# A change to a kernel

A Trainium2 kernel in Tile. Each change is traced through the code before it is run; then its result is given, and at the end why.

## The inputs

The reference program's inputs, by name, type and shape:

~~~text
x: float32 [32, 112, 512]
ctx_2048: float32 [32, 375, 512]
mask_BxS2_bf1: bool [32, 375]
L0_xattn_Wq: float32 [512, 512]
L0_xattn_Wk: float32 [512, 512]
L0_xattn_Wv: float32 [512, 512]
L0_xattn_Wo: float32 [512, 512]
L0_xattn_ln_gamma: float32 [512]
L0_xattn_ln_beta: float32 [512]
L0_xattn_gate: float32 [1]
~~~

## The kernel

This version passes the check below.

~~~python
import heapq
import math
from contextlib import ExitStack
import concourse.bass as bass
import concourse.tile as tile
from concourse import mybir
from concourse.masks import make_identity
from concourse._compat import with_exitstack
F32 = mybir.dt.float32
F32R = mybir.dt.float32r
F16 = mybir.dt.float16
U32 = mybir.dt.uint32
AF = mybir.ActivationFunctionType
ALU = mybir.AluOpType
AX = mybir.AxisListType
PSUM = bass.MemoryType.PSUM
G = 4
H = 16
HD = 32
KT = 4
NC3 = 3
CP = 125
NAT = 6
CW = 126
NS = NC3 * CW
KP = NS + 2
VP = 2 * HD + 2
BIG = 32768.0
EXP_MASK = 0x7F800000
LOG_TOP = 12.0 * math.log(2.0)
EPS = 1e-5
SQRT_D = math.sqrt(512.0)
@with_exitstack
def xattn_kernel(
    ctx: ExitStack,
    tc: tile.TileContext,
    x: bass.AP,
    cx: bass.AP,
    mask: bass.AP,
    wq: bass.AP,
    wk: bass.AP,
    wv: bass.AP,
    wo: bass.AP,
    gamma: bass.AP,
    beta: bass.AP,
    gate: bass.AP,
    out: bass.AP,
):
    nc = tc.nc
    B, NQ, D = x.shape
    NG = B // G
    GQ = G * NQ
    AW = GQ + 16
    keep = ctx.enter_context(tc.tile_pool(name="keep", bufs=1))
    ps_pj = ctx.enter_context(tc.tile_pool(name="ps_pj", bufs=3, space=PSUM))
    ps_qk = ctx.enter_context(tc.tile_pool(name="ps_qk", bufs=2, space=PSUM))
    ps_mx = ctx.enter_context(tc.tile_pool(name="ps_mx", bufs=2, space=PSUM))
    ps_av = ctx.enter_context(tc.tile_pool(name="ps_av", bufs=1, space=PSUM))
    def kt(shape, dt, name):
        return keep.tile(shape, dt, name=name, tag=name)
    seq = [0]
    queue = []
    clock = [0.0]
    def put(pos, fn, *a):
        seq[0] += 1
        heapq.heappush(queue, (pos, seq[0], fn, a))
    def later(delay, fn, *a):
        put(clock[0] + delay, fn, *a)
    def drain():
        while queue:
            pos, _, fn, a = heapq.heappop(queue)
            clock[0] = pos
            fn(*a)
    def nm(s):
        seq[0] += 1
        return f"{s}_{seq[0]}"
    def bank():
        return ps_pj.tile([128, 512], F32, name=nm("pj"), tag="pj")
    ident = kt([128, 128], F32, "ident")
    wT = {}
    for w in "kvqo":
        wT[w] = (kt([128, KT, D], F32R, f"w{w}h"), kt([128, KT, D], F32R, f"w{w}l"))
    bk = kt([128, KT], F32, "bk")
    bv = kt([128, KT], F32, "bv")
    qmx = kt([128, 1], F32, "qmx")
    tg = kt([128, 1], F32, "tg")
    mbias = kt([128, NC3, B], F32, "mbias")
    mrow = kt([B, KP], F16, "mrow")
    kst_all = kt([128, 2, H, KP], F16, "kst")
    qst_all = kt([128, 3, H, NQ], F16, "qst")
    vct_all = kt([128, 2, NC3, H, VP], F16, "vct")
    at_all = kt([128, 2, NAT, AW], F16, "at")
    kst = [kst_all[:, i] for i in range(2)]
    qst = [qst_all[:, i] for i in range(3)]
    vct = [vct_all[:, i] for i in range(2)]
    ath = [at_all[:, 0, i] for i in range(NAT)]
    atl = [at_all[:, 1, i] for i in range(NAT)]
    aTh = kt([128, KT, NC3, CW], F32R, "aTh")
    aTl = kt([128, KT, NC3, CW], F32R, "aTl")
    khi = kt([128, KT, KP], F16, "khi")
    klo = kt([128, KT, KP], F16, "klo")
    x_pool = ctx.enter_context(tc.tile_pool(name="x_pool", bufs=1))
    cx_pool = ctx.enter_context(tc.tile_pool(name="cx_pool", bufs=2))
    def load_ctx(b):
        t = cx_pool.tile([128, NC3, D], F32, name=nm("cx"), tag="cx")
        src = cx[b].rearrange("(p c) f -> p c f", c=NC3)
        nc.sync.dma_start(out=t[0:112], in_=src[0:112])
        nc.sync.dma_start(out=t[112:CP], in_=src[112:CP])
        return t
    st = {}
    def load_next(b):
        st["cx", b] = load_ctx(b)
    w_pool = ctx.enter_context(tc.tile_pool(name="w_pool", bufs=2))
    xt_pool = ctx.enter_context(tc.tile_pool(name="xt_pool", bufs=1))
    q_pool = ctx.enter_context(tc.tile_pool(name="q_pool", bufs=2))
    mhalf = kt([128, NC3], F32, "mhalf")
    half = kt([128, KT], F32, "half")
    def ln(b, gap=1.2, lag=2.0):
        t = st["cx", b]
        s6 = w_pool.tile([128, NC3, 6], F32, name=nm("s6"), tag="s6")
        mv = w_pool.tile([128, NC3, 2], F32, name=nm("mv"), tag="mv")
        rs = w_pool.tile([128, NC3], F32, name=nm("rs"), tag="rs")
        ve = w_pool.tile([128, NC3], F32, name=nm("ve"), tag="ve")
        def stats(c):
            ins = nc.vector.bn_stats(out=s6[:CP, c], in_=t[:CP, c])
            if b in (1, 2):
                tc.keep_in_program_order(ins)
            nc.vector.bn_aggr(out=mv[:CP, c], in_=s6[:CP, c])
        def rstd():
            nc.gpsimd.tensor_scalar(out=ve[:CP], in0=mv[:CP, :, 1], scalar1=EPS, scalar2=None, op0=ALU.add)
            nc.gpsimd.tensor_tensor(rs[:CP], ve[:CP], mhalf[:CP], op=ALU.pow)
        def norm(c):
            nc.vector.tensor_scalar(
                out=t[:CP, c],
                in0=t[:CP, c],
                scalar1=mv[:CP, c, 0:1],
                scalar2=rs[:CP, c : c + 1],
                op0=ALU.subtract,
                op1=ALU.mult,
            )
        for c in range(NC3):
            later(gap * c, stats, c)
            later(gap * (c + 3) + lag, norm, c)
        later(gap * 2 + 0.1, rstd)
    def t_chunk(b, c):
        t = st["cx", b]
        p = bank()
        for k in range(KT):
            nc.tensor.transpose(p[:, 128 * k : 128 * k + CP], t[:CP, c, 128 * k : 128 * k + 128], ident[:CP, :CP])
        pv = p.rearrange("p (k s) -> p k s", k=KT)[:, :, 0:CP]
        hi, lo = aTh[:, :, c, 0:CP], aTl[:, :, c, 0:CP]
        later(0.5, lambda: nc.scalar.copy(hi, pv))
        later(1.3, lambda: nc.vector.tensor_tensor(lo, pv, hi, op=ALU.subtract))
    def split3(p, lhs, rhs, data_left=True):
        pairs = ((0, 0), (0, 1), (1, 0)) if data_left else ((0, 0), (1, 0), (0, 1))
        fns = []
        for i, (a, b) in enumerate(pairs):
            for k in range(KT):
                first, last = i == 0 and k == 0, i == 2 and k == KT - 1
                fns.append((lhs(a, k), rhs(b, k), first, last))
        for l, r, f, s in fns:
            nc.tensor.matmul(p, l, r, start=f, stop=s)
    def k_proj(b, m):
        p = bank()
        a = (aTh, aTl)
        split3(
            p[:, :NS],
            lambda i, k: wT["k"][i][:, k, 128 * m : 128 * m + 128],
            lambda i, k: a[i][:, k].rearrange("p c s -> p (c s)"),
            data_left=False,
        )
        pv, hi, lo, bi = p[:, :NS], khi[:, m, 0:NS], klo[:, m, 0:NS], bk[:, m : m + 1]
        later(2.0, lambda: nc.scalar.activation(hi, pv, AF.Identity, bias=bi))
        later(
            2.8,
            lambda: nc.vector.scalar_tensor_tensor(
                out=lo, in0=pv, scalar=bi, in1=hi, op0=ALU.add, op1=ALU.subtract
            ),
        )
    def q_load(g):
        t = x_pool.tile([128, G, D], F32, name=nm("x"), tag="x")
        nc.sync.dma_start(out=t[:NQ], in_=x[G * g : G * g + G].rearrange("b q f -> q b f"))
        st["x", g] = t
    def over(t, off, n=KT):
        d = "a b c d"[: 2 * len(t.shape) - 3]
        f = t.rearrange(f"p {d} -> p ({d})")
        return f[:, off : off + 2 * n * D].bitcast(F32).rearrange("p (m i) -> p m i", m=n)
    nat = {
        "k": over(qst_all, 0),
        "q": over(kst_all, H * KP),
        "v": over(vct_all, 2 * NC3 * H * VP - 2 * KT * D),
        "o": over(at_all, 0),
    }
    def load_perm(t, w):
        for j in range(4):
            nc.sync.dma_start(
                out=t[32 * j : 32 * j + 32],
                in_=w[128 * j : 128 * j + 128].rearrange("(m d) i -> d m i", d=HD),
            )
    def load_nat(t, w):
        nc.sync.dma_start(out=t, in_=w.rearrange("(m p) i -> p m i", p=128))
    def spread_max(dst, col):
        p = bank()
        n = col.shape[0]
        nc.tensor.matmul(p[:, :n], col.broadcast_to([n, 128]), ident[:n, :n], start=True, stop=True)
        later(0.5, lambda: nc.vector.tensor_reduce(out=dst, in_=p[:, :n], axis=AX.X, op=ALU.max))
    def pow2(dst, src):
        nc.vector.tensor_scalar(
            out=dst.bitcast(U32), in0=src.bitcast(U32), scalar1=EXP_MASK, scalar2=None, op0=ALU.bitwise_and
        )
    def k_stack(b, j):
        t = kst[b % 2]
        if j == 0:
            nc.sync.dma_start(out=t[96:97], in_=mrow[b : b + 1].unsqueeze(1).broadcast_to([1, H, KP]))
        for r, s in ((0, khi), (64, khi), (32, klo)):
            nc.sync.dma_start(out=t[r : r + 32, 4 * j : 4 * j + 4], in_=s[32 * j : 32 * j + 32])
    def v_proj(b, c):
        p = bank()
        a = (aTh, aTl)
        split3(
            p[:CP],
            lambda i, k: a[i][:, k, c, 0:CP],
            lambda i, k: wT["v"][i][:, k],
        )
        v = vct[b % 2]
        pv = p[:CP].rearrange("p (h d) -> p h d", h=H)
        hi, lo = v[:CP, c, :, 0:HD], v[:CP, c, :, HD + 1 : VP - 1]
        later(2.7, lambda: nc.scalar.copy(hi, pv))
        later(3.5, lambda: nc.vector.tensor_tensor(lo, pv, hi, op=ALU.subtract))
    def q_scale(g, norm=False):
        t = st["x", g]
        ax = w_pool.tile([128, G + 1], F32, name=nm("ax"), tag="ax")
        d = q_pool.tile([128, 1], F32, name=nm("d"), tag="d")
        sc = q_pool.tile([128, 1], F32, name=nm("sc"), tag="sc", bufs=3)
        def top(i):
            if norm:
                sq = ps_qk.tile([128, D], F32, name=nm("sq"), tag="qk")
                nc.scalar.activation(sq[:NQ], t[:NQ, i], AF.Square, accum_out=ax[:NQ, i : i + 1])
                return
            nc.vector.tensor_reduce(
                out=ax[:NQ, i : i + 1], in_=t[:NQ, i], axis=AX.X, op=ALU.max, apply_absolute_value=True
            )
        def tops():
            nc.vector.tensor_reduce(out=ax[:NQ, G : G + 1], in_=ax[:NQ, 0:G], axis=AX.X, op=ALU.max)
            spread_max(d, ax[:NQ, G : G + 1])
        def fin():
            if norm:
                nc.gpsimd.tensor_tensor(d, d, half[:, 0:1], op=ALU.pow)
                nc.vector.tensor_scalar(out=d, in0=d, scalar1=1.0 / SQRT_D, scalar2=None, op0=ALU.mult)
            nc.vector.tensor_scalar(out=d, in0=d, scalar1=qmx, scalar2=1e-30, op0=ALU.mult, op1=ALU.max)
            pow2(sc, d)
            nc.vector.tensor_scalar(out=d, in0=sc, scalar1=1.0 / 1024.0, scalar2=None, op0=ALU.mult)
            nc.vector.reciprocal(d, d)
            nc.vector.tensor_scalar(
                out=sc, in0=sc, scalar1=1.0 / (1024.0 * math.sqrt(HD)), scalar2=None, op0=ALU.mult
            )
        for i in range(G):
            later(0.6 * i, top, i)
        later(2.5, tops)
        later(3.4, fin)
        st["d", g] = d
        st["sc", g] = sc
        st["xT", g] = tuple(xt_pool.tile([128, KT, GQ], F32R, name=nm("xT"), tag=f"xT{i}") for i in range(2))
        st["q", g] = tuple(q_pool.tile([128, G, KT, NQ], F16, name=nm("q"), tag=f"q{i}") for i in range(2))
    def q_trans(g, k):
        t = st["x", g]
        hi, lo = st["xT", g]
        p = bank()
        for i in range(G):
            nc.tensor.transpose(
                p[:, NQ * i : NQ * i + NQ], t[:NQ, i, 128 * k : 128 * k + 128], ident[:NQ, :NQ]
            )
        later(0.5, lambda: nc.scalar.copy(hi[:, k], p[:, :GQ]))
        later(1.3, lambda: nc.vector.tensor_tensor(lo[:, k], p[:, :GQ], hi[:, k], op=ALU.subtract))
    def q_proj(g, m):
        p = bank()
        xT = st["xT", g]
        split3(
            p[:, :GQ],
            lambda i, k: wT["q"][i][:, k, 128 * m : 128 * m + 128],
            lambda i, k: xT[i][:, k],
            data_left=False,
        )
        hi, lo = st["q", g]
        d = st["d", g]
        pv = p[:, :GQ].rearrange("p (b q) -> p b q", b=G)
        later(2.4, lambda: nc.scalar.activation(hi[:, :, m], pv, AF.Copy, scale=d))
        later(
            3.2,
            lambda: nc.vector.scalar_tensor_tensor(
                out=lo[:, :, m], in0=pv, scalar=d, in1=hi[:, :, m], op0=ALU.mult, op1=ALU.subtract
            ),
        )
    def q_stack(b):
        g, i = divmod(b, G)
        hi, lo = st["q", g]
        t = qst[b % 3]
        for r, s in ((0, hi), (32, hi), (64, lo)):
            for j in range(4):
                nc.sync.dma_start(out=t[r : r + 32, 4 * j : 4 * j + 4], in_=s[32 * j : 32 * j + 32, i])
    def max_head(b, h):
        if h == 0:
            st["M", b] = w_pool.tile([128, H], F32, name=nm("M"), tag="M")
        p = ps_mx.tile([128, 512], F32, name=nm("mx"), tag="mx")
        nc.tensor.matmul(p[:NQ, :NS], qst[b % 3][:97, h], kst[b % 2][:97, h, 0:NS], start=True, stop=True)
        m = st["M", b][:NQ, h : h + 1]
        later(0.3, lambda: nc.vector.tensor_reduce(out=m, in_=p[:NQ, :NS], axis=AX.X, op=ALU.max))
    def max_rows(b):
        p = bank()
        nc.tensor.transpose(p[:H, :NQ], st["M", b][:NQ], ident[:NQ, :NQ])
        mm = w_pool.tile([H, 2, NQ], F16, name=nm("mm"), tag="mm")
        t = qst[b % 3]
        def rows():
            nc.vector.tensor_scalar(out=mm[:, 0], in0=p[:H, :NQ], scalar1=-1.0 / BIG, scalar2=None, op0=ALU.mult)
            nc.vector.scalar_tensor_tensor(
                out=mm[:, 1], in0=mm[:, 0], scalar=-BIG, in1=p[:H, :NQ], op0=ALU.mult, op1=ALU.subtract
            )
            for r in range(2):
                nc.sync.dma_start(out=t[97 + r : 98 + r], in_=mm[:, r])
        later(0.3, rows)
    def at_slot(b, g, c):
        return (3 * (4 * b + g) + c) % NAT
    def qk(b, g, c):
        p = ps_qk.tile([128, 512], F32, name=nm("qk"), tag="qk")
        k, q = kst[b % 2], qst[b % 3]
        for i in range(4):
            h = 4 * g + i
            nc.tensor.matmul(
                p[:, NQ * i : NQ * i + NQ], k[:99, h, CW * c : CW * c + 128], q[:99, h], start=True, stop=True
            )
        s = at_slot(b, g, c)
        e = e_pool.tile([128, D], F32, name=nm("e"), tag="e")
        sc = st["sc", b // G][:CP]
        bi = mbias[:CP, c, b : b + 1]
        hi, lo = ath[s][:CP, :GQ], atl[s][:CP, :GQ]
        later(0.3, lambda: nc.scalar.activation(e[:CP, :GQ], p[:CP, :GQ], AF.Exp, bias=bi, scale=sc))
        later(0.9, lambda: nc.scalar.activation(hi, p[:CP, :GQ], AF.Exp, bias=bi, scale=sc))
        later(1.7, lambda: nc.gpsimd.tensor_tensor(lo, e[:CP, :GQ], hi, op=ALU.subtract))
    def av(b, g):
        if g == 0:
            st["o", b] = o_pool.tile([128, H, HD], F32, name=nm("o"), tag="o")
        p = ps_av.tile([128, 4, VP], F32, name=nm("av"), tag="av")
        v = vct[b % 2]
        for i in range(4):
            h = 4 * g + i
            for c in range(NC3):
                s = at_slot(b, g, c)
                nc.tensor.matmul(
                    p[:, i, 0 : VP - 1], ath[s][:CP, NQ * i : NQ * i + 128], v[:CP, c, h, 0 : VP - 1],
                    start=c == 0, stop=False, skip_group_check=True,
                )
            for c in range(NC3):
                s = at_slot(b, g, c)
                nc.tensor.matmul(
                    p[:, i, 0 : HD + 1], atl[s][:CP, NQ * i : NQ * i + 128], v[:CP, c, h, 0 : HD + 1],
                    start=False, stop=c == 2, skip_group_check=True,
                )
        t = w_pool.tile([128, 4, HD], F32, name=nm("t"), tag="t")
        u = w_pool.tile([128, 4, HD], F32, name=nm("u"), tag="u", bufs=1)
        r = w_pool.tile([128, 4, 1], F32, name=nm("r"), tag="r")
        o = st["o", b][:NQ, 4 * g : 4 * g + 4]
        def evac():
            nc.vector.reciprocal(r[:NQ], p[:NQ, :, HD : HD + 1])
            nc.vector.tensor_tensor(u[:NQ], p[:NQ, :, 0:HD], t[:NQ], op=ALU.add)
            nc.vector.tensor_tensor(o, u[:NQ], r[:NQ].broadcast_to([NQ, 4, HD]), op=ALU.mult)
        later(0.8, lambda: nc.scalar.copy(t[:NQ], p[:NQ, :, HD + 1 : VP - 1]))
        later(1.3, evac)
    def o_trans(b):
        xf = w_pool.tile([128, D], F32, name=nm("xf"), tag="xf")
        nc.sync.dma_start(out=xf[:NQ], in_=x[b])
        st["xf", b] = xf
        p = bank()
        o = st["o", b].rearrange("p h d -> p (h d)")
        for k in range(KT):
            nc.tensor.transpose(p[:, NQ * k : NQ * k + NQ], o[:NQ, 128 * k : 128 * k + 128], ident[:NQ, :NQ])
        oT = tuple(o_pool.tile([128, KT, NQ], F32R, name=nm("oT"), tag=f"oT{i}") for i in range(2))
        st["oT", b] = oT
        def his():
            for k in range(KT):
                nc.scalar.activation(oT[0][:, k], p[:, NQ * k : NQ * k + NQ], AF.Identity, bias=bv[:, k : k + 1])
        def los():
            for k in range(KT):
                nc.vector.scalar_tensor_tensor(
                    out=oT[1][:, k],
                    in0=p[:, NQ * k : NQ * k + NQ],
                    scalar=bv[:, k : k + 1],
                    in1=oT[0][:, k],
                    op0=ALU.add,
                    op1=ALU.subtract,
                )
        later(0.5, his)
        later(1.6, los)
    def o_proj(b):
        p = bank()
        oT = st["oT", b]
        split3(p[:NQ], lambda i, k: oT[i][:, k], lambda i, k: wT["o"][i][:, k])
        xf = st["xf", b]
        def fin():
            nc.vector.scalar_tensor_tensor(
                out=xf[:NQ], in0=p[:NQ], scalar=tg[:NQ], in1=xf[:NQ], op0=ALU.mult, op1=ALU.add
            )
            nc.sync.dma_start(out=out[b], in_=xf[:NQ])
        later(2.8, fin)
    e_pool = ctx.enter_context(tc.tile_pool(name="e_pool", bufs=3))
    with tc.tile_pool(name="prep", bufs=1) as prep:
        bb = over(at_all, 2 * KT * D, 1)[:, 0]
        g4 = prep.tile([2 * KT, 128], F32, name="g4")
        gT = prep.tile([128, 2 * KT], F32, name="gT")
        gmx = prep.tile([128, 1], F32, name="gmx")
        mk = prep.tile([B, CP * NC3], mybir.dt.uint8, name="mk")
        mf = prep.tile([B, NC3, CW], F32, name="mf")
        gt = prep.tile([128, 1], F32, name="gt")
        rbig = prep.tile([1, KP], F16, name="rbig")
        rone = prep.tile([1, KP], F16, name="rone")
        def small(name, n=KT):
            return prep.tile([128, n], F32, name=name)
        ss = {w: small(f"ss_{w}") for w in "kqv"}
        rn = {w: small(f"rn_{w}") for w in "kqv"}
        up = {w: small(f"up_{w}") for w in "kv"}
        dn = {w: small(f"dn_{w}") for w in "kv"}
        gm = small("gm", 1)
        bm = small("bm", 1)
        ones = small("ones", 1)
        sb = small("sb")
        bias = {"k": bk, "v": bv}
        def norm_a(w, m, sq):
            nc.scalar.activation(sq, nat[w][:, m], AF.Square, accum_out=ss[w][:, m : m + 1])
        def norm_v(w, m, sq):
            nc.vector.scalar_tensor_tensor(
                out=sq, in0=nat[w][:, m], scalar=1.0, in1=nat[w][:, m], op0=ALU.mult, op1=ALU.mult,
                accum_out=ss[w][:, m : m + 1],
            )
        def norms(w):
            nc.gpsimd.tensor_scalar(out=ss[w], in0=ss[w], scalar1=1e-30, scalar2=None, op0=ALU.max)
            nc.gpsimd.tensor_tensor(rn[w], ss[w], half, op=ALU.pow)
        def dot(w, m):
            t = e_pool.tile([128, D], F32, name=nm("dot"), tag="e")
            nc.gpsimd.tensor_tensor(t, nat[w][:, m], bb, op=ALU.mult)
            later(
                1.5,
                lambda: nc.scalar.activation(t, t, AF.Copy, accum_out=bias[w][:, m : m + 1]),
            )
        def factors(w):
            nc.vector.tensor_scalar(out=rn[w], in0=rn[w], scalar1=gmx, scalar2=1e-30, op0=ALU.mult, op1=ALU.max)
            pow2(dn[w], rn[w])
            nc.vector.tensor_scalar(out=dn[w], in0=dn[w], scalar1=1.0 / 1024.0, scalar2=None, op0=ALU.mult)
            nc.vector.reciprocal(up[w], dn[w])
        def scale_v(w, m, by):
            nc.vector.tensor_scalar(
                out=nat[w][:, m], in0=nat[w][:, m], scalar1=by[:, m : m + 1], scalar2=None, op0=ALU.mult
            )
        def scale_a(w, m, by):
            nc.scalar.activation(nat[w][:, m], nat[w][:, m], AF.Copy, scale=by[:, m : m + 1])
        def turn_raw(w, k, rows):
            hi, lo = wT[w][0][:, k], wT[w][1][:, k]
            p = bank()
            for m in range(KT):
                nc.tensor.transpose(p[:, 128 * m : 128 * m + 128], nat[w][:, m, 128 * k : 128 * k + 128], ident)
            s = rows[:, k : k + 1]
            t = e_pool.tile([128, D], F32, name=nm("raw"), tag="e")
            later(0.5, lambda: nc.scalar.activation(t, p, AF.Copy, scale=s))
            later(1.0, lambda: nc.scalar.activation(hi, p, AF.Copy, scale=s))
            later(1.6, lambda: nc.gpsimd.tensor_tensor(lo, t, hi, op=ALU.subtract))
        def turn(w, k, rows=None):
            hi, lo = wT[w][0][:, k], wT[w][1][:, k]
            p = bank()
            for m in range(KT):
                nc.tensor.transpose(p[:, 128 * m : 128 * m + 128], nat[w][:, m, 128 * k : 128 * k + 128], ident)
            if rows is None:
                later(0.5, lambda: nc.scalar.copy(hi, p))
                later(1.1, lambda: nc.vector.tensor_tensor(lo, p, hi, op=ALU.subtract))
            else:
                s = rows[:, k : k + 1]
                later(0.5, lambda: nc.scalar.activation(hi, p, AF.Copy, scale=s))
                later(
                    1.1,
                    lambda: nc.vector.scalar_tensor_tensor(
                        out=lo, in0=p, scalar=s, in1=hi, op0=ALU.mult, op1=ALU.subtract
                    ),
                )
        def gamma_cols():
            p = bank()
            nc.tensor.transpose(p[:, : 2 * KT], g4, ident[: 2 * KT, : 2 * KT])
            nc.vector.tensor_copy(gT, p[:, : 2 * KT])
            nc.vector.tensor_reduce(out=gm, in_=gT[:, :KT], axis=AX.X, op=ALU.max, apply_absolute_value=True)
            nc.vector.scalar_tensor_tensor(
                out=sb, in0=gT[:, KT:], scalar=1.0, in1=gT[:, KT:], op0=ALU.mult, op1=ALU.mult, accum_out=bm
            )
            q = bank()
            nc.tensor.matmul(q[:, :128], gm.broadcast_to([128, 128]), ident, start=True, stop=True)
            nc.tensor.matmul(q[:, 128:129], bm.broadcast_to([128, 128]), ones, start=True, stop=True)
            def total():
                nc.vector.tensor_reduce(out=gmx, in_=q[:, :128], axis=AX.X, op=ALU.max)
                nc.vector.tensor_scalar(out=bm, in0=q[:, 128:129], scalar1=1e-30, scalar2=None, op0=ALU.max)
                nc.gpsimd.tensor_tensor(bm, bm, half[:, 0:1], op=ALU.pow)
                nc.vector.scalar_tensor_tensor(
                    out=gmx, in0=gmx, scalar=SQRT_D, in1=bm, op0=ALU.mult, op1=ALU.add
                )
            later(0.5, total)
        def q_bound():
            nc.vector.tensor_reduce(out=qmx, in_=rn["q"], axis=AX.X, op=ALU.max)
            spread_max(qmx, qmx)
            later(0.6, lambda: nc.vector.tensor_scalar(out=qmx, in0=qmx, scalar1=SQRT_D, scalar2=None, op0=ALU.mult))
        def masks():
            nc.vector.memset(mf, 0.0)
            nc.vector.tensor_copy(mf[:, :, 0:CP], mk.rearrange("b (p c) -> b c p", c=NC3))
            nc.vector.memset(mrow, 0.0)
            nc.vector.tensor_scalar(
                out=mrow[:, 0:NS].rearrange("b (c p) -> b c p", c=NC3),
                in0=mf,
                scalar1=BIG,
                scalar2=-BIG,
                op0=ALU.mult,
                op1=ALU.add,
            )
            p = bank()
            for c in range(NC3):
                nc.tensor.transpose(p[:CW, c * B : c * B + B], mf[:, c], ident[:B, :B])
            nc.vector.tensor_scalar(
                out=mbias[:CW],
                in0=p[:CW, : NC3 * B].rearrange("p (c b) -> p c b", c=NC3),
                scalar1=1e30,
                scalar2=-1e30,
                op0=ALU.mult,
                op1=ALU.add,
            )
            nc.vector.tensor_scalar(out=mbias[:CW], in0=mbias[:CW], scalar1=LOG_TOP, scalar2=None, op0=ALU.add)
        def const_rows():
            for t in qst:
                nc.sync.dma_start(out=t[96:97], in_=rbig[:, 0:NQ].unsqueeze(1).broadcast_to([1, H, NQ]))
            for t in kst:
                nc.sync.dma_start(out=t[97:98], in_=rbig.unsqueeze(1).broadcast_to([1, H, KP]))
                nc.sync.dma_start(out=t[98:99], in_=rone.unsqueeze(1).broadcast_to([1, H, KP]))
        def pads():
            nc.gpsimd.memset(khi[:, :, NS:KP], 0.0)
            nc.gpsimd.memset(klo[:, :, NS:KP], 0.0)
            nc.gpsimd.memset(vct_all[:, :, :, :, HD : HD + 1], 1.0)
        with tc.manual_schedule():
            make_identity(nc, ident)
            nc.gpsimd.memset(half, 0.5)
            nc.gpsimd.memset(ones, 1.0)
            nc.gpsimd.memset(mhalf, -0.5)
            nc.gpsimd.memset(aTh[:, :, :, CP:CW].bitcast(F32), 0.0)
            nc.gpsimd.memset(aTl[:, :, :, CP:CW].bitcast(F32), 0.0)
            nc.gpsimd.memset(rbig, BIG)
            nc.gpsimd.memset(rone, 1.0)
            nc.scalar.activation(tg, half[:, 0:1], AF.Exp)
            nc.sync.dma_start(out=g4[:KT], in_=gamma.rearrange("(k p) -> k p", p=128))
            nc.sync.dma_start(out=g4[KT:], in_=beta.rearrange("(k p) -> k p", p=128))
            load_perm(nat["k"], wk)
            load_next(0)
            nc.sync.dma_start(out=bb, in_=beta.partition_broadcast(128))
            load_perm(nat["q"], wq)
            q_load(0)
            nc.sync.dma_start(out=mk, in_=mask)
            nc.sync.dma_start(out=gt, in_=gate.partition_broadcast(128))
            load_nat(nat["v"], wv)
            if B > 1:
                load_next(1)
            load_nat(nat["o"], wo)
            sq = [ps_qk.tile([128, D], F32, name=nm("sq"), tag="qk") for _ in range(2)]
            put(3.5, gamma_cols)
            put(5.0, norm_a, "k", 0, sq[0])
            put(5.6, norm_a, "k", 1, sq[0])
            put(5.0, norm_v, "k", 2, sq[1])
            put(5.6, norm_v, "k", 3, sq[1])
            put(6.5, norms, "k")
            put(7.0, ln, 0, 0.6, 0.8)
            put(8.9, factors, "k")
            put(9.0, scale_v, "k", 0, up["k"])
            put(9.0, scale_a, "k", 1, up["k"])
            put(9.1, scale_v, "k", 2, up["k"])
            put(9.1, scale_a, "k", 3, up["k"])
            for k in range(KT):
                put(10.5 + 0.5 * k, turn, "k", k, gT)
                put(12.2 + 0.6 * k, dot, "k", k)
            for c in range(NC3):
                put(11.2 + 0.6 * c, t_chunk, 0, c)
            drain()
        put(16.9, lambda: nc.vector.tensor_tensor(bk, bk, up["k"], op=ALU.mult))
        for m in range(KT):
            put(15.5 + 1.92 * m, k_proj, 0, m)
            put(15.5 + 0.4 * m, scale_v, "q", m, dn["k"])
            put(15.9 + 0.6 * m, norm_a, "q", m, sq[0])
        put(18.4, norms, "q")
        put(20.0, q_bound)
        put(17.5, q_scale, 0, True)
        for k in range(KT):
            put(18.7 + 1.0 * k, turn, "q", k)
        for k in range(KT):
            put(21.7 + 0.4 * k, q_trans, 0, k)
        for m in range(KT):
            put(24.4 + 2.3 * m, q_proj, 0, m)
            put(22.0 + 0.6 * m, dot, "v", m)
            put(22.0 + 0.6 * m, norm_a, "v", m, sq[1])
        put(24.5, norms, "v")
        put(26.0, factors, "v")
        for m in range(KT):
            put(26.5 + 0.4 * m, scale_v, "v", m, up["v"])
        put(28.2, lambda: nc.vector.tensor_tensor(bv, bv, up["v"], op=ALU.mult))
        for k in range(KT):
            put(28.8 + 0.8 * k, turn, "v", k, gT)
        put(32.0, pads)
        put(23.0, const_rows)
        put(34.0, masks)
        put(34.0, lambda: nc.scalar.activation(tg, gt, AF.Tanh))
        for k in range(KT):
            put(36.0 + 0.5 * k, turn_raw, "o", k, dn["v"])
        put(38.0, lambda: nc.gpsimd.memset(at_all[:, :, :, GQ:AW], 0.0))
        drain()
    o_pool = ctx.enter_context(tc.tile_pool(name="o_pool", bufs=1))
    if NG > 1:
        q_load(1)
    if B > 2:
        load_next(2)
    L = 30.4
    for t in range(B):
        z = t * L
        if t:
            for m in range(KT):
                put(z + 2.57 * m, k_proj, t, m)
        for j in range(4):
            put(z + 12.0 + 2.0 * j, k_stack, t, j)
        put(z + 1.0, q_stack, t)
        for c in range(NC3):
            put(z + 10.3 + 4.1 * c, v_proj, t, c)
            if t + 1 < B:
                put(z + 13.8 + 4.1 * c, t_chunk, t + 1, c)
        for h in range(H):
            put(z + 17.0 + 1.55 * h, max_head, t, h)
        put(z + 42.2, max_rows, t)
        if t + 1 < B:
            put(z + 3.0, ln, t + 1)
        if t + 3 < B:
            put(z + 23.0, load_next, t + 3)
        g, r = divmod(t, G)
        g += 1
        if g < NG:
            if r == 0:
                put(z + 0.3, q_scale, g)
                for k in range(KT):
                    put(z + 2.58 + 2.57 * k, q_trans, g, k)
            if r == 1 and g + 1 < NG:
                put(z + 23.1, q_load, g + 1)
            put(z + 26.3, q_proj, g, r)
        for hg in range(4):
            for c in range(NC3):
                put(z + 46.0 + 2.0 * (3 * hg + c), qk, t, hg, c)
            put(z + 46.0 + 6.0 * hg + 7.6, av, t, hg)
        put(z + 2 * L + 15.0, o_trans, t)
        put(z + 2 * L + 22.8, o_proj, t)
    drain()
_INS = (
    "x",
    "ctx_2048",
    "mask_BxS2_bf1",
    "L0_xattn_Wq",
    "L0_xattn_Wk",
    "L0_xattn_Wv",
    "L0_xattn_Wo",
    "L0_xattn_ln_gamma",
    "L0_xattn_ln_beta",
    "L0_xattn_gate",
)
def kernel(**inputs):
    import numpy as _np
    import concourse.bacc as _bacc
    from concourse.bass_utils import run_bass_kernel_spmd as _run
    nc = _bacc.Bacc("TRN2", target_bir_lowering=False, num_devices=1)
    arrays, args = {}, []
    for name in _INS:
        a = _np.ascontiguousarray(inputs[name])
        if a.dtype == _np.bool_:
            a = a.view(_np.uint8)
        arrays[f"in_{name}_dram"] = a
        args.append(nc.dram_tensor(f"in_{name}_dram", a.shape, mybir.dt.from_np(a.dtype), kind="ExternalInput").ap())
    shape = tuple(inputs["x"].shape)
    args.append(nc.dram_tensor("out_0_dram", shape, F32, kind="ExternalOutput").ap())
    with tile.TileContext(nc, schedule_with_timeline_sim=True) as tc:
        xattn_kernel(tc, *args)
    r = _run(nc, [arrays], core_ids=[0])
    return r.results[0]["out_0_dram"]
~~~

## The check

Each version is built for the chip and then run in the instruction-level simulator with its race detector on. The run must end, and the outputs must be finite and agree with the reference within bounds. A version can fail by a data race, a semaphore race, a deadlock, NaN or inf, wrong values, a read of memory that it has not written, or a refusal by the build. The simulator fills memory that was never written with NaN and refuses most reads of bytes that still belong to an earlier tile. Tile gives a tile its slot at its first write; tiles of one tag take their slots in the order in which the code first writes them, while other ready work may be reordered; a deadlock over slots is found when the kernel is built.

## Change 1, to the kernel above

~~~diff
--- before.py
+++ after.py
@@ -227,16 +227,12 @@
         hi, lo = v[:CP, c, :, 0:HD], v[:CP, c, :, HD + 1 : VP - 1]
         later(2.7, lambda: nc.scalar.copy(hi, pv))
         later(3.5, lambda: nc.vector.tensor_tensor(lo, pv, hi, op=ALU.subtract))
-    def q_scale(g, norm=False):
+    def q_scale(g, lag=2.5):
         t = st["x", g]
         ax = w_pool.tile([128, G + 1], F32, name=nm("ax"), tag="ax")
         d = q_pool.tile([128, 1], F32, name=nm("d"), tag="d")
         sc = q_pool.tile([128, 1], F32, name=nm("sc"), tag="sc", bufs=3)
         def top(i):
-            if norm:
-                sq = ps_qk.tile([128, D], F32, name=nm("sq"), tag="qk")
-                nc.scalar.activation(sq[:NQ], t[:NQ, i], AF.Square, accum_out=ax[:NQ, i : i + 1])
-                return
             nc.vector.tensor_reduce(
                 out=ax[:NQ, i : i + 1], in_=t[:NQ, i], axis=AX.X, op=ALU.max, apply_absolute_value=True
             )
@@ -244,9 +240,6 @@
             nc.vector.tensor_reduce(out=ax[:NQ, G : G + 1], in_=ax[:NQ, 0:G], axis=AX.X, op=ALU.max)
             spread_max(d, ax[:NQ, G : G + 1])
         def fin():
-            if norm:
-                nc.gpsimd.tensor_tensor(d, d, half[:, 0:1], op=ALU.pow)
-                nc.vector.tensor_scalar(out=d, in0=d, scalar1=1.0 / SQRT_D, scalar2=None, op0=ALU.mult)
             nc.vector.tensor_scalar(out=d, in0=d, scalar1=qmx, scalar2=1e-30, op0=ALU.mult, op1=ALU.max)
             pow2(sc, d)
             nc.vector.tensor_scalar(out=d, in0=sc, scalar1=1.0 / 1024.0, scalar2=None, op0=ALU.mult)
@@ -256,8 +249,8 @@
             )
         for i in range(G):
             later(0.6 * i, top, i)
-        later(2.5, tops)
-        later(3.4, fin)
+        later(lag, tops)
+        later(lag + 0.9, fin)
         st["d", g] = d
         st["sc", g] = sc
         st["xT", g] = tuple(xt_pool.tile([128, KT, GQ], F32R, name=nm("xT"), tag=f"xT{i}") for i in range(2))
@@ -436,9 +429,11 @@
         def dot(w, m):
             t = e_pool.tile([128, D], F32, name=nm("dot"), tag="e")
             nc.gpsimd.tensor_tensor(t, nat[w][:, m], bb, op=ALU.mult)
-            later(
-                1.5,
-                lambda: nc.scalar.activation(t, t, AF.Copy, accum_out=bias[w][:, m : m + 1]),
+            later(4.0, lambda: nc.scalar.activation(t, t, AF.Copy, accum_out=bias[w][:, m : m + 1]))
+        def dot_v(w, m):
+            nc.vector.scalar_tensor_tensor(
+                out=sq[1], in0=nat[w][:, m], scalar=1.0, in1=bb, op0=ALU.mult, op1=ALU.mult,
+                accum_out=bias[w][:, m : m + 1],
             )
         def factors(w):
             nc.vector.tensor_scalar(out=rn[w], in0=rn[w], scalar1=gmx, scalar2=1e-30, op0=ALU.mult, op1=ALU.max)
@@ -547,8 +542,8 @@
             nc.scalar.activation(tg, half[:, 0:1], AF.Exp)
             nc.sync.dma_start(out=g4[:KT], in_=gamma.rearrange("(k p) -> k p", p=128))
             nc.sync.dma_start(out=g4[KT:], in_=beta.rearrange("(k p) -> k p", p=128))
+            load_next(0)
             load_perm(nat["k"], wk)
-            load_next(0)
             nc.sync.dma_start(out=bb, in_=beta.partition_broadcast(128))
             load_perm(nat["q"], wq)
             q_load(0)
@@ -559,54 +554,65 @@
                 load_next(1)
             load_nat(nat["o"], wo)
             sq = [ps_qk.tile([128, D], F32, name=nm("sq"), tag="qk") for _ in range(2)]
+            def warm(n):
+                p = ps_mx.tile([128, 512], F32, name=nm("warm"), tag="mx")
+                for _ in range(n):
+                    nc.tensor.matmul(p[:, :128], ident, ident, start=True, stop=True)
             put(3.5, gamma_cols)
-            put(5.0, norm_a, "k", 0, sq[0])
-            put(5.6, norm_a, "k", 1, sq[0])
-            put(5.0, norm_v, "k", 2, sq[1])
-            put(5.6, norm_v, "k", 3, sq[1])
-            put(6.5, norms, "k")
-            put(7.0, ln, 0, 0.6, 0.8)
-            put(8.9, factors, "k")
-            put(9.0, scale_v, "k", 0, up["k"])
-            put(9.0, scale_a, "k", 1, up["k"])
-            put(9.1, scale_v, "k", 2, up["k"])
-            put(9.1, scale_a, "k", 3, up["k"])
+            put(5.0, ln, 0, 0.7, 1.2)
+            put(5.1, warm, 12)
+            for m in range(3):
+                put(8.7 + 0.65 * m, norm_a, "k", m, sq[0])
+            put(9.7, norm_v, "k", 3, sq[1])
+            put(10.8, norms, "k")
+            for m in range(3):
+                put(10.3 + 0.6 * m, dot_v, "k", m)
+            put(12.1, factors, "k")
+            put(12.7, scale_v, "k", 0, up["k"])
+            put(12.7, scale_a, "k", 1, up["k"])
+            put(13.1, scale_v, "k", 2, up["k"])
+            put(13.3, scale_a, "k", 3, up["k"])
+            for c in range(NC3):
+                put(10.4 + 0.5 * c, t_chunk, 0, c)
+            put(12.4, warm, 6)
             for k in range(KT):
-                put(10.5 + 0.5 * k, turn, "k", k, gT)
-                put(12.2 + 0.6 * k, dot, "k", k)
-            for c in range(NC3):
-                put(11.2 + 0.6 * c, t_chunk, 0, c)
+                put(13.9 + 0.5 * k, turn, "k", k, gT)
+            put(17.9, dot_v, "k", 3)
+            put(18.5, lambda: nc.vector.tensor_tensor(bk, bk, up["k"], op=ALU.mult))
+            for m in range(KT):
+                put(16.9 + 1.95 * m, k_proj, 0, m)
+                put(18.6 + 0.4 * m, scale_v, "q", m, dn["k"])
+                put(19.0 + 0.65 * m, norm_a, "q", m, sq[0])
+                put(17.5 + 1.2 * m, dot, "v", m)
+            put(20.3, q_scale, 0, 5.0)
+            put(22.0, norms, "q")
+            put(23.6, q_bound)
+            put(20.75, turn, "q", 0)
+            put(22.65, turn, "q", 1)
+            put(23.1, turn, "q", 2)
+            put(24.65, turn, "q", 3)
+            put(22.7, q_trans, 0, 0)
+            put(23.2, q_trans, 0, 1)
+            put(24.7, q_trans, 0, 2)
+            put(25.1, q_trans, 0, 3)
+            put(23.0, const_rows)
+            for m in range(KT):
+                put(26.5 + 2.3 * m, q_proj, 0, m)
+                put(25.6 + 0.65 * m, norm_a, "v", m, sq[1])
+                put(29.7 + 0.4 * m, scale_v, "v", m, up["v"])
+            put(28.0, norms, "v")
+            put(29.0, factors, "v")
+            put(31.3, lambda: nc.vector.tensor_tensor(bv, bv, up["v"], op=ALU.mult))
+            for k in range(KT):
+                put((31.15, 31.2, 33.45, 33.5)[k], turn, "v", k, gT)
+            put(34.0, pads)
             drain()
-        put(16.9, lambda: nc.vector.tensor_tensor(bk, bk, up["k"], op=ALU.mult))
-        for m in range(KT):
-            put(15.5 + 1.92 * m, k_proj, 0, m)
-            put(15.5 + 0.4 * m, scale_v, "q", m, dn["k"])
-            put(15.9 + 0.6 * m, norm_a, "q", m, sq[0])
-        put(18.4, norms, "q")
-        put(20.0, q_bound)
-        put(17.5, q_scale, 0, True)
+        masks()
+        nc.scalar.activation(tg, gt, AF.Tanh)
         for k in range(KT):
-            put(18.7 + 1.0 * k, turn, "q", k)
-        for k in range(KT):
-            put(21.7 + 0.4 * k, q_trans, 0, k)
-        for m in range(KT):
-            put(24.4 + 2.3 * m, q_proj, 0, m)
-            put(22.0 + 0.6 * m, dot, "v", m)
-            put(22.0 + 0.6 * m, norm_a, "v", m, sq[1])
-        put(24.5, norms, "v")
-        put(26.0, factors, "v")
-        for m in range(KT):
-            put(26.5 + 0.4 * m, scale_v, "v", m, up["v"])
-        put(28.2, lambda: nc.vector.tensor_tensor(bv, bv, up["v"], op=ALU.mult))
-        for k in range(KT):
-            put(28.8 + 0.8 * k, turn, "v", k, gT)
-        put(32.0, pads)
-        put(23.0, const_rows)
-        put(34.0, masks)
-        put(34.0, lambda: nc.scalar.activation(tg, gt, AF.Tanh))
-        for k in range(KT):
-            put(36.0 + 0.5 * k, turn_raw, "o", k, dn["v"])
-        put(38.0, lambda: nc.gpsimd.memset(at_all[:, :, :, GQ:AW], 0.0))
+            turn_raw("o", k, dn["v"])
+            drain()
+        nc.gpsimd.memset(at_all[:, :, :, GQ:AW], 0.0)
         drain()
     o_pool = ctx.enter_context(tc.tile_pool(name="o_pool", bufs=1))
     if NG > 1:
@@ -619,18 +625,19 @@
         if t:
             for m in range(KT):
                 put(z + 2.57 * m, k_proj, t, m)
+        f = z if t else -10.0
         for j in range(4):
-            put(z + 12.0 + 2.0 * j, k_stack, t, j)
-        put(z + 1.0, q_stack, t)
+            put(f + 12.0 + 2.0 * j, k_stack, t, j)
+        put(f + 1.0, q_stack, t)
         for c in range(NC3):
-            put(z + 10.3 + 4.1 * c, v_proj, t, c)
+            put(f + 10.3 + 4.1 * c, v_proj, t, c)
             if t + 1 < B:
-                put(z + 13.8 + 4.1 * c, t_chunk, t + 1, c)
+                put(f + 13.8 + 4.1 * c, t_chunk, t + 1, c)
         for h in range(H):
             put(z + 17.0 + 1.55 * h, max_head, t, h)
         put(z + 42.2, max_rows, t)
         if t + 1 < B:
-            put(z + 3.0, ln, t + 1)
+            put(f + 3.0, ln, t + 1)
         if t + 3 < B:
             put(z + 23.0, load_next, t + 3)
         g, r = divmod(t, G)
~~~

### Trace

**Step 1. The diff in order.**
- `q_scale(g, lag=2.5)`: the `norm` branch goes. A third `qk` PSUM tile goes with it. `tops` runs at `lag`, `fin` at `lag + 0.9`.
- `dot`: its ScalarE read moves from +1.5 to +4.0 (tag `e`, 3 slots). New `dot_v` writes `sq[1]` and a `bias` column.
- `load_next(0)` moves ahead of `load_perm(nat["k"], wk)`.
- New `warm`: matmuls into tag `mx` (2 slots).
- The prologue gets new positions. K, Q and V work moves inside `tc.manual_schedule()`. `masks`, the gate and `turn_raw` come afterwards.
- Main loop: `f = -10.0` for t=0 shifts `k_stack`, `q_stack`, `v_proj`, `t_chunk` and `ln`.

**Step 2. q_scale.** Does `fin` find `qmx` written? `q_scale` runs at 20.3 with lag 5.0, so `tops` is at 25.3, its reduce at 25.8 and `fin` at 26.2. `q_bound` at 23.6 reduces at 24.1 and scales at 24.2. `d` is read first at 26.5+2.4=28.9. The max-abs bound multiplied by `qmx` (which carries `SQRT_D`) is what groups g≥1 already use. By position the order is right.

**Step 3. dot_v legality and names.** `sq` is bound before `drain()` calls the closure. The output is fp32 in PSUM and both inputs are in SBUF, so the PSUM page of the Trainium skill allows the 4-byte VectorE write. The `accum_out` columns are disjoint.

**Step 4. K bias scaling.** Columns 0..2 are dotted at 10.3, 10.9 and 11.5, before `scale_*` at 12.7..13.3. Column 3 is dotted at 17.9, after scaling, and `bk` times `up` at 18.5 then scales it twice. Is that wrong values? A K bias adds the same `q·bk` to every unmasked key, and softmax cancels that. The earlier code dotted all four columns after scaling. An fp16 overflow would need a large doubly scaled bias, which the page does not show. No failure is established here.

**Step 5. K chain.** `ln` stats run at 5.0, 5.7, 6.4, `rstd` at 6.5, norms at 8.3, 9.0, 9.7. `t_chunk` at 10.4, 10.9, 11.4 finishes its low parts by 12.7. Sums are done by 10.0, `norms` runs at 10.8, `factors` at 12.1. The last `turn` K low part is at 16.5 and `k_proj` starts at 16.9. The first bias read is at 18.9, after 18.5. Closed by those positions.

**Step 6. Tag e.** Dot tiles are first written at 17.5, 18.7, 19.9, 21.1. The fourth needs the first one's slot, read by ScalarE at 21.5. ScalarE work before 21.5 needs no GpSimd work after 21.1, so there is no cycle. The passing code also overcommits in written order (`turn` K 2 at 11.5 took a fourth `pj` bank while `turn` K 0 was read until 11.6), so a cross-engine wait of this form is accepted.

**Step 7. Tag pj, three banks, now inside the manual schedule.** The tiles around 22.7, with first write and last VectorE read, are:
- K projection 2: 20.8, read 23.6
- `turn` Q 1: 22.65, read 23.75
- `q_trans` 0: 22.7, read 24.0
- K projection 3: 22.75, read 22.75+2.8=25.55
- `turn` Q 2: 23.1, read 24.2
- `q_trans` 1: 23.2, read 24.5
- `q_bound` bank: 23.6, read 24.1

K projection 3 waits for VectorE at 23.6. `turn` Q 2 waits for 23.75 and `q_trans` 1 for 24.0. None of those reads needs a later TensorE instruction, so these three pass.

**Step 8. Does the q_bound bank find a slot?** When TensorE reaches `nc.tensor.matmul(p[:, :n], col.broadcast_to(...), ...)` of `spread_max`, the three banks hold K projection 3, `turn` Q 2 and `q_trans` 1. Their last readers are the VectorE low-part subtractions at 25.55, 24.2 and 24.5. On VectorE, `tensor_reduce(out=dst, in_=p[:, :n])` of `q_bound` stands at 24.1, ahead of all three, and it reads the bank that has no slot. The VectorE queue is strict FIFO by the TensorE page of the Trainium skill. If the block keeps the written order, VectorE waits for the matmul, the matmul waits for a bank, and every bank waits for a later VectorE instruction. That is a closed cycle. Before the change this work stood after the `with tc.manual_schedule()` block, where ready work could be reordered, and `q_bound` at 20.0 stood among other neighbours.

**Step 9. const_rows against nat["q"].** `nat["q"] = over(kst_all, H * KP)`. With KP=380 that is the start of `kst[1]`, covering 4096 of its 6080 fp16 elements. `const_rows` at 23.0 writes partitions 97 and 98 of every `kst` with 32768.0 and 1.0. `turn` Q 2 at 23.1 and Q 3 at 24.65 read `nat["q"]` after it in written order; before, the last `turn` Q was at 21.7. Partition 97 would read as fp32 0x78007800, about 1e34. The Q projection would then overflow fp16 into inf. This is a second fault, and it shows only if the kernel builds and runs.

**Step 10. Remaining places.** `nat["k"]` is last read at 17.9, before the `qst` constants. `warm` has `start=True` and no reader. V: dots read raw `nat["v"]` by 21.1, sums at 25.6..27.55, `norms` at 28.0, `factors` at 29.0, scaling up to 30.9, the first `turn` at 31.15, `bv` multiplied at 31.3. `pads` at 34.0 follows the last V `turn` at 33.5, which has traced its reads of the overlaid bytes. For t=0 the `f` shift puts `k_stack` at 2.0, after the prologue has drained.

**Step 11. Weighing.** Two faults stand. The bank cycle of step 8 would be met first, while slots are assigned at build. It rests on the manual block holding each engine to written order, which its name suggests but no printed line states. If VectorE work could be reordered there, step 9 would bring inf or NaN instead. The forecast is a deadlock over the `pj` banks at `q_bound`, with inf/NaN as the alternative.

Verdict before the run: it deadlocks (chance of passing: 4 in 100).

### Result

The version deadlocked.

~~~text
DeadlockException: Deadlock detected!
Tile x_224_621 (needed by I-622, InstDMACopy from kernel.py::182) is waiting for a slot of tag 'x' of pool 'x_pool' (bufs=1); all of that tag's slots are held by x_2_166.
Tile xf_2618_2527 (needed by I-2528, InstDMACopy from kernel.py::363) is waiting for a slot of tag 'xf' of pool 'w_pool' (bufs=2); all of that tag's slots are held by xf_2243_1461, xf_2417_1970.
Tile cx_2013_793 (needed by I-794, InstDMACopy from kernel.py::107) is waiting for a slot of tag 'cx' of pool 'cx_pool' (bufs=2); all of that tag's slots are held by cx_225_623, cx_3_171.
Tile pj_165_418 (needed by I-419, InstMatmult from kernel.py::205) is waiting for a slot of tag 'pj' of pool 'ps_pj' (bufs=3); all of that tag's slots are held by pj_156_383, pj_159_404, pj_162_410.
If the tiles on a line above must be live at the same time, raise bufs= for their tag or give some of them another tag.
  line 686, in kernel: with tile.TileContext(nc, schedule_with_timeline_sim=True) as tc:
~~~

## Trying a fix

Step 8: `pj_165_418` is the `q_bound` bank of `spread_max` (line 205); `pj_156_383`, `pj_159_404`, `pj_162_410` match its three holders. `q_bound` must stand after some of their releases, yet before `fin`. Step 9's slip needs `const_rows` after the last `turn` Q.

~~~diff
--- before.py
+++ after.py
@@ -587,5 +587,5 @@
             put(20.3, q_scale, 0, 5.0)
             put(22.0, norms, "q")
-            put(23.6, q_bound)
+            put(24.6, q_bound)
             put(20.75, turn, "q", 0)
             put(22.65, turn, "q", 1)
@@ -596,5 +596,5 @@
             put(24.7, q_trans, 0, 2)
             put(25.1, q_trans, 0, 3)
-            put(23.0, const_rows)
+            put(25.0, const_rows)
             for m in range(KT):
                 put(26.5 + 2.3 * m, q_proj, 0, m)
~~~

At 24.6 two holders are released, by reads at 24.2 and 24.5, so the matmul precedes its reduce at 25.1; `qmx` is scaled at 25.2, before `fin` at 26.2. `q_trans` 2 now waits for 25.1. The `tops` bank waits for 25.75, just before its own reduce at 25.8. `const_rows` follows `turn` Q 3. A later bank cycle or a main-loop fault remains the risk, but the recounted order shows none. Chance of passing: 85 in 100.

The patched version passed the check.

The run confirms the two moves together, in the build and in the simulator; the patched version was not run on a chip. Neither hunk was tested alone, so the `const_rows` move is not proven necessary by a run. The patch cures the fault and gives up an early `q_bound`. "must stand after some of their releases" is false: near 22.1, after `norms`, K projection 2 alone holds a bank.

## Why change 1 failed

A tile of a full tag needs a release that does not stand behind its own reader on an in-order engine. Here the reduce of `q_bound` stood at 24.1 on VectorE, ahead of the last reads of all three holders at 24.2, 24.5 and 25.55, and it needed the matmul that had no bank. The positions in the code give this order; that `tc.manual_schedule()` keeps it follows from its name and fits the message. In the starting kernel `q_bound` stood at 20.0 outside that block, where ready work could be reordered.

On a chip. The build stops while the instructions are being ordered, so no program exists and nothing reaches a chip.

The trace in hindsight. Step 8 decided it. The result supports its assumption about written order.

Two side statements are false. Step 1, "A third `qk` PSUM tile goes with it": `top(i)` allocated one per `i`, so four further tiles go. Step 2, "`d` is read first at 26.5+2.4=28.9": `fin` already reads `d` at 26.2; 28.9 is the first projection read.

Step 9's second fault stands in the code, but no run showed it, since the build stopped first. In the patched version `put(25.0, const_rows)` follows `turn` Q 3 at 24.65. The double scaling in step 4 was left open; the patch does not touch it, and the patched version passed with it.

To carry over. When work moves into a block that keeps the written order, list for each new tile of a full tag the last readers of the tiles holding its slots, and check that at least one slot is released without waiting, in an in-order queue or through other engines, for the new tile's own first write or reader. Check too that constants written over an overlaid buffer come after its last read.
